# Rescheduling of an LightGCN scoring kernel: tile groups and stores, startup order, the item-degree broadcast, and the interleaving of propagation with scoring

A Trainium2 kernel in raw Bass, reviewed for correctness before it was run.

## The reference

~~~python
import numpy as np
import jax
import jax.numpy as jnp
def _softmax(x, axis=-1):
    return jax.nn.softmax(x, axis=axis)
def _gelu(x):
    return jax.nn.gelu(x, approximate=True)
def _silu(x):
    return jax.nn.silu(x)
def _sigmoid(x):
    return jax.nn.sigmoid(x)
def _layernorm(x, axis=-1, eps=1e-05):
    m = jnp.mean(x, axis=axis, keepdims=True)
    v = jnp.var(x, axis=axis, keepdims=True)
    return (x - m) / jnp.sqrt(v + eps)
def _scatter_add(tgt, idx, src, axis=0):
    return tgt.at[idx].add(src)
def _segment_sum(src, seg, n):
    return jax.ops.segment_sum(src, seg, n)
kernel_name = 'mk_rec_standalone_d1_rec_r8_f21417'
def setup_inputs(seed: int=0):
    np.random.seed(seed)
    _w = jnp.asarray
    def _rec_inputs():
        import jax
        import jax.numpy as jnp
        _rk = jax.random.key(seed)
        r_user_item_matrix = jax.random.uniform(jax.random.fold_in(_rk, 1), (2048, 750), jnp.float32, 0.0, 1)
        r_user_emb = -2.51807e-05 + 0.0199885 * jax.random.normal(jax.random.fold_in(_rk, 2), (2048, 64), jnp.float32)
        return (r_user_item_matrix, r_user_emb)
    r_user_item_matrix, r_user_emb = _rec_inputs()
    def _L0_rec_setup():
        import jax, jax.numpy as jnp
        import numpy as np
        U, I, F, H = (1000, 750, 128, 64)
        key = jax.random.key(seed)
        ks = jax.random.split(key, 7)
        return {'user_item_matrix': jax.random.uniform(ks[0], (U, I), dtype=jnp.float32), 'item_feature_matrix': jax.random.normal(ks[1], (I, F), dtype=jnp.float32), 'user_emb': jax.random.normal(ks[2], (U, H), dtype=jnp.float32) * 0.02, 'feat_w': jax.random.normal(ks[3], (F, H), dtype=jnp.float32) * (1.0 / np.sqrt(F)), 'feat_b': jax.random.normal(ks[4], (H,), dtype=jnp.float32) * 0.01, 'gcn_w': jax.random.normal(ks[5], (H, H), dtype=jnp.float32) * (1.0 / np.sqrt(H)), 'gcn_b': jax.random.normal(ks[6], (H,), dtype=jnp.float32) * 0.01}
    _L0_rec_all = _L0_rec_setup()
    _L0_rec_in = {k: v for k, v in _L0_rec_all.items() if k in ('item_feature_matrix', 'feat_w', 'feat_b', 'gcn_w', 'gcn_b')}
    del _L0_rec_all
    return {'r_user_item_matrix': r_user_item_matrix, 'r_user_emb': r_user_emb, 'L0_rec_item_feature_matrix': _L0_rec_in['item_feature_matrix'], 'L0_rec_feat_w': _L0_rec_in['feat_w'], 'L0_rec_feat_b': _L0_rec_in['feat_b'], 'L0_rec_gcn_w': _L0_rec_in['gcn_w'], 'L0_rec_gcn_b': _L0_rec_in['gcn_b']}
def reference(r_user_item_matrix, r_user_emb, L0_rec_item_feature_matrix, L0_rec_feat_w, L0_rec_feat_b, L0_rec_gcn_w, L0_rec_gcn_b):
    import jax
    import jax.numpy as jnp
    def _L0_rec_ref(user_item_matrix, item_feature_matrix, user_emb, feat_w, feat_b, gcn_w, gcn_b):
        import jax, jax.numpy as jnp
        import numpy as np
        U, I, F, H = (1000, 750, 128, 64)
        R = user_item_matrix
        d_u = jnp.clip(1.0 + R.sum(axis=1), 1e-08) ** (-0.5)
        d_i = jnp.clip(1.0 + R.sum(axis=0), 1e-08) ** (-0.5)
        item_feats = item_feature_matrix @ feat_w + feat_b
        fu = d_u[:, None] * user_emb
        fi = d_i[:, None] * item_feats
        support_u = d_u[:, None] * (fu + R @ fi)
        support_i = d_i[:, None] * (fi + R.T @ fu)
        user_out = support_u @ gcn_w + gcn_b
        item_out = support_i @ gcn_w + gcn_b
        return user_out @ item_out.T
    y = _L0_rec_ref(r_user_item_matrix, L0_rec_item_feature_matrix, r_user_emb, L0_rec_feat_w, L0_rec_feat_b, L0_rec_gcn_w, L0_rec_gcn_b)
    return y
_drawn_inputs = setup_inputs
def setup_inputs(seed=0):
    import zlib
    import numpy as np
    out = dict(_drawn_inputs(seed))
    spreads = {}
    factors = {}
    for name, (base, spread) in spreads.items():
        noise = np.random.default_rng([zlib.crc32(name.encode()), seed]).standard_normal(out[name].shape)
        drawn = base * np.exp(spread * noise) if base else spread * noise
        out[name] = jnp.asarray(drawn.astype(out[name].dtype))
    for name, factor in factors.items():
        out[name] = (out[name] * factor).astype(out[name].dtype)
    return out
~~~

## The kernel before

This version passed the check below.

~~~python
from contextlib import ExitStack
import concourse.bass as bass
from concourse import mybir
def lightgcn_scores(
    nc: bass.Bass,
    ratings: bass.AP,
    user_emb: bass.AP,
    user_emb_T: bass.AP,
    item_feat_T: bass.AP,
    small: bass.AP,
    scores: bass.AP,
):
    f32, f32r = mybir.dt.float32, mybir.dt.float32r
    ALU, ACT, AX = mybir.AluOpType, mybir.ActivationFunctionType, mybir.AxisListType
    P = 128
    USERS, ITEMS = ratings.shape
    H = user_emb.shape[1]
    TILES = USERS // P
    CHUNKS = 6
    IC = ITEMS // CHUNKS
    HALF = ITEMS // 2
    HPAD = HALF + 1
    UNITS = 4
    UW = USERS // UNITS // 2
    LOADS = [(0, 1), (1, 1)] + [(t, 2) for t in range(2, TILES, 2)]
    GROUPS = [(0, 1), (1, 1), (2, 2)] + [(t, 4) for t in range(4, TILES, 4)]
    NG = len(GROUPS)
    FLOOR = 1e-8
    R_dram = ratings.rearrange("(p t) i -> p t i", p=P)
    E_dram = user_emb.rearrange("(p t) h -> p t h", p=P)
    Y_dram = scores.rearrange("(p t) i -> p t i", p=P)
    def load_of(tile):
        return next(n for n, (t, k) in enumerate(LOADS) if t <= tile < t + k)
    with ExitStack() as ctx:
        def sb(name, shape, dt=f32):
            return ctx.enter_context(nc.sbuf_tensor(name, shape, dt))
        def sem(name):
            return ctx.enter_context(nc.semaphore(name))
        R = sb("R", [P, TILES, ITEMS])
        RT = sb("RT", [IC, CHUNKS, USERS])
        Y = sb("Y", [P, TILES, ITEMS])
        S = sb("S", [P, small.shape[1]])
        E = sb("E", [P, TILES, H])
        ET = sb("ET", [P, UNITS, UW])
        FT = sb("FT", [P, ITEMS])
        WD = sb("WD", [P, P])
        ident, WW, fwT = S[:, 0:P], S[:, P:2 * P], S[0:H, 2 * P:3 * P]
        gb, fb = S[:, 3 * P:3 * P + 1], S[0:H, 3 * P + 1:3 * P + 2]
        FW = sb("FW", [P, 2 * H])
        X = sb("X", [IC, CHUNKS, H])
        half_neg = sb("half_neg", [P, TILES])
        rsum = sb("rsum", [P, TILES])
        rdeg = sb("rdeg", [P, TILES])
        du = sb("du", [P, TILES])
        duE = sb("duE", [P, TILES, H])
        csum = sb("csum", [IC, CHUNKS, NG])
        cdeg = sb("cdeg", [IC, CHUNKS])
        cdeg1 = sb("cdeg1", [IC, CHUNKS])
        di = sb("di", [IC, CHUNKS])
        diX = sb("diX", [IC, CHUNKS, 2, H])
        DU = sb("DU", [P, UNITS, UW])
        DI = sb("DI", [P, 2, HALF])
        duT = sb("duT", [TILES, P])
        duET = sb("duET", [P, UNITS, UW])
        AG = sb("AG", [P, 2, HALF])
        us = sb("us", [P, 2, UW])
        vs = sb("vs", [P, 2, HALF])
        UO = sb("UO", [P, UNITS, 2, UW], f32r)
        Vh = sb("Vh", [P, 2, HPAD], f32r)
        Vl = sb("Vl", [P, 2, HPAD], f32r)
        PB = [ctx.enter_context(nc.psum_tensor(f"PB{i}", [P, 2, 512], f32)) for i in range(4)]
        s_load = [sem(f"s_load{n}") for n in range(len(LOADS))]
        s_small, s_feat, s_E, s_ET = (sem(f"s_{n}") for n in ("small", "feat", "E", "ET"))
        s_wd0, s_wd, s_exp, s_pads = sem("s_wd0"), sem("s_wd"), sem("s_exp"), sem("s_pads")
        s_fw_mm, s_fw, s_x_mm, s_x = (sem(f"s_{n}") for n in ("fw_mm", "fw", "x_mm", "x"))
        s_rsum, s_rdeg, s_du, s_duE = (sem(f"s_{n}") for n in ("rsum", "rdeg", "du", "duE"))
        s_T, s_RT = sem("s_T"), sem("s_RT")
        s_cdeg, s_di, s_diX = sem("s_cdeg"), sem("s_di"), sem("s_diX")
        s_duT_mm, s_duT, s_du_out, s_DU, s_duET = (sem(f"s_{n}") for n in ("duT_mm", "duT", "du_out", "DU", "duET"))
        s_DI_mm, s_DI = sem("s_DI_mm"), sem("s_DI")
        s_A, s_AG, s_V = sem("s_A"), sem("s_AG"), sem("s_V")
        s_B, s_us, s_uhi, s_ulo = (sem(f"s_{n}") for n in ("B", "us", "uhi", "ulo"))
        s_vs, s_vhi, s_vlo = (sem(f"s_{n}") for n in ("vs", "vhi", "vlo"))
        s_C, s_Y, s_stored = sem("s_C"), [sem("s_Y0"), sem("s_Y1")], sem("s_stored")
        du_dram = nc.dram_tensor("du_rows", (TILES, P), f32, kind="Internal").ap()
        block = ctx.enter_context(nc.Block())
        def by(t):
            return t % 2
        TURN = [1, 0, 1, 1] * 3 + [0, 1, 0, 1]
        def moved(t):
            return TURN[:t + 1].count(TURN[t])
        SCORES = (3, 0, 2)
        @block.sync
        def _(sp):
            sp.dma_start(S[:, :], small).then_inc(s_small, 16)
            sp.dma_start(FT[:, :], item_feat_T).then_inc(s_feat, 16)
            for n, (t, k) in enumerate(LOADS):
                sp.dma_start(R[:, t:t + k, :], R_dram[:, t:t + k, :]).then_inc(s_load[n], 16)
                if n == 1:
                    sp.dma_start(E[:, :, :], E_dram).then_inc(s_E, 16)
            sp.dma_start(ET[:, :, :], user_emb_T.rearrange("p (q n) -> p q n", q=UNITS)).then_inc(s_ET, 16)
            sp.wait_ge(s_duT, 1)
            sp.dma_start(du_dram, duT[:, :]).then_inc(s_du_out, 16)
            sp.wait_ge(s_du_out, 16)
            by_half = du_dram.rearrange("(q h j) p -> h q (j p)", q=UNITS, h=2)
            for h in range(2):
                sp.dma_start(DU[H * h:H * h + H, :, :],
                             by_half[h:h + 1].to_broadcast([H, UNITS, UW])).then_inc(s_DU, 16)
            for t in range(0, TILES, 2):
                for k in range(2):
                    if TURN[:t + 2].count(k):
                        sp.wait_ge(s_Y[k], TURN[:t + 2].count(k))
                sp.dma_start(Y_dram[:, t:t + 2, :], Y[:, t:t + 2, :]).then_inc(s_stored, 16)
            sp.wait_ge(s_stored, 16 * (TILES // 2))
        def move_scores(eng, copy, t):
            eng.wait_ge(s_C, t + 1)
            copy(Y[:, t, :].rearrange("p (b i) -> p b i", b=2),
                 PB[SCORES[t % 3]][:, :, 0:HALF]).then_inc(s_Y[TURN[t]], 1)
        @block.scalar
        def _(act):
            for g, (t, k) in enumerate(GROUPS):
                for c in range(CHUNKS):
                    act.wait_ge(s_T, CHUNKS * g + c + 1)
                    nc.scalar.activation(RT[:, c, t * P:(t + k) * P], PB[1 + c // 2][0:IC, c % 2, 0:k * P],
                                         ACT.Identity, accum_out=csum[:, c, g:g + 1]).then_inc(s_RT, 1)
            act.wait_ge(s_DI_mm, 1)
            nc.scalar.copy(DI[:, :, :], PB[3][:, :, 0:HALF]).then_inc(s_DI, 1)
            def user_high(q):
                act.wait_ge(s_us, q + 1)
                for h in range(2):
                    rows = slice(H * h, H * h + H)
                    nc.scalar.activation(UO[rows, q, h, :], us[rows, q % 2, :], ACT.Identity,
                                         bias=gb[rows, :]).then_inc(s_uhi, 1)
            user_high(0)
            act.wait_ge(s_A, 1)
            nc.scalar.copy(AG[:, 0, :], PB[0][:, 0, 0:HALF]).then_inc(s_AG, 1)
            for b in range(2):
                act.wait_ge(s_vs, b + 1)
                nc.scalar.activation(Vh[:, b, 0:HALF], vs[:, b, :], ACT.Identity, bias=gb[:, :]).then_inc(s_vhi, 1)
            for q in range(1, UNITS + 1):
                if q < UNITS:
                    user_high(q)
                for t in range(4 * q - 4, 4 * q):
                    if TURN[t] == 1:
                        move_scores(act, nc.scalar.copy, t)
        @block.gpsimd
        def _(pool):
            nc.gpsimd.memset(half_neg[:, :], -0.5).then_inc(s_exp, 1)
            nc.gpsimd.memset(WD[:, :], 0.0).then_inc(s_wd0, 1)
            pool.wait_ge(s_small, 16)
            pool.wait_ge(s_wd0, 1)
            for h in range(2):
                b = slice(H * h, H * h + H)
                nc.gpsimd.tensor_copy(WD[b, b], WW[b, b]).then_inc(s_wd, 1)
            pool.wait_ge(s_wd, 2)
            pool.wait_ge(s_exp, 1)
            pool.wait_ge(s_E, 16)
            for n, (t, k) in enumerate(LOADS):
                pool.wait_ge(s_rdeg, n + 1)
                if n >= 1:
                    pool.wait_ge(s_duE, n)
                nc.gpsimd.tensor_tensor(du[:, t:t + k], rdeg[:, t:t + k], half_neg[:, t:t + k],
                                        ALU.pow).then_inc(s_du, 1)
                pool.wait_ge(s_du, n + 1)
                nc.gpsimd.tensor_tensor(duE[:, t:t + k, :], E[:, t:t + k, :],
                                        du[:, t:t + k].unsqueeze(2).to_broadcast([P, k, H]),
                                        ALU.mult).then_inc(s_duE, 1)
            pool.wait_ge(s_duE, len(LOADS))
            pool.wait_ge(s_cdeg, 2)
            nc.gpsimd.tensor_tensor(di[:, :], cdeg1[:, :], half_neg[0:IC, 0:CHUNKS], ALU.pow).then_inc(s_di, 1)
            pool.wait_ge(s_di, 1)
            pool.wait_ge(s_ET, 16)
            pool.wait_ge(s_DU, 32)
            for q in range(UNITS):
                if q >= 1:
                    pool.wait_ge(s_duET, q)
                nc.gpsimd.tensor_tensor(duET[:, q, :], ET[:, q, :], DU[:, q, :], ALU.mult).then_inc(s_duET, 1)
        @block.vector
        def _(dve):
            nc.vector.memset(Vh[:, :, HALF:HPAD].bitcast(f32), 0.0).then_inc(s_pads, 1)
            nc.vector.memset(Vl[:, :, HALF:HPAD].bitcast(f32), 0.0).then_inc(s_pads, 1)
            def degrees(n):
                t, k = LOADS[n]
                dve.wait_ge(s_load[n], 16)
                nc.vector.reduce_sum(rsum[:, t:t + k], R[:, t:t + k, :], AX.X).then_inc(s_rsum, 1)
                dve.wait_ge(s_rsum, n + 1)
                nc.vector.tensor_scalar(rdeg[:, t:t + k], rsum[:, t:t + k], 1.0, FLOOR,
                                        ALU.add, ALU.max).then_inc(s_rdeg, 1)
            dve.wait_ge(s_fw_mm, 1)
            nc.vector.tensor_copy(FW[:, :], PB[0][:, 0, 0:2 * H]).then_inc(s_fw, 1)
            dve.wait_ge(s_fw, 1)
            dve.wait_ge(s_x_mm, 1)
            nc.vector.tensor_tensor(X[:, :, :], PB[0][0:IC, 1, 0:CHUNKS * H].rearrange("p (c h) -> p c h", c=CHUNKS),
                                    FW[0:IC, H:2 * H].unsqueeze(1).to_broadcast([IC, CHUNKS, H]),
                                    ALU.add).then_inc(s_x, 1)
            for n in range(len(LOADS)):
                degrees(n)
            dve.wait_ge(s_duT_mm, 1)
            nc.vector.tensor_copy(duT[:, :], PB[1][0:TILES, 0, 0:P]).then_inc(s_duT, 1)
            dve.wait_ge(s_RT, NG * CHUNKS)
            nc.vector.reduce_sum(cdeg[:, :], csum[:, :, :], AX.X).then_inc(s_cdeg, 1)
            dve.wait_ge(s_cdeg, 1)
            nc.vector.tensor_scalar(cdeg1[:, :], cdeg[:, :], 1.0, FLOOR, ALU.add, ALU.max).then_inc(s_cdeg, 1)
            dve.wait_ge(s_di, 1)
            dve.wait_ge(s_x, 1)
            for a in range(2):
                nc.vector.tensor_tensor(diX[:, :, a, :], X[:, :, :],
                                        di[:, :].unsqueeze(2).to_broadcast([IC, CHUNKS, H]),
                                        ALU.mult).then_inc(s_diX, 1)
            def user_scaled(q):
                dve.wait_ge(s_B, q + 1)
                if q == 0:
                    dve.wait_ge(s_DU, 32)
                if q >= 2:
                    dve.wait_ge(s_uhi, 2 * q - 2)
                nc.vector.tensor_tensor(us[:, q % 2, :], PB[1][:, q % 2, UW * (q // 2):UW * (q // 2) + UW],
                                        DU[:, q, :], ALU.mult).then_inc(s_us, 1)
            def user_low(q):
                dve.wait_ge(s_us, q + 1)
                for h in range(2):
                    dve.wait_ge(s_uhi, 2 * q + h + 1)
                    rows, other = slice(H * h, H * h + H), slice(H - H * h, 2 * H - H * h)
                    nc.vector.scalar_tensor_tensor(out=UO[other, q, h, :], in0=us[rows, q % 2, :],
                                                   scalar=gb[rows, :], in1=UO[rows, q, h, :].bitcast(f32),
                                                   op0=ALU.add, op1=ALU.subtract).then_inc(s_ulo, 1)
            user_scaled(0)
            dve.wait_ge(s_small, 16)
            user_low(0)
            dve.wait_ge(s_A, 1)
            nc.vector.tensor_copy(AG[:, 1, :], PB[0][:, 1, 0:HALF]).then_inc(s_AG, 1)
            dve.wait_ge(s_DI, 1)
            for b in range(2):
                dve.wait_ge(s_V, b + 1)
                nc.vector.tensor_tensor(vs[:, b, :], PB[2][:, b, 0:HALF], DI[:, b, :], ALU.mult).then_inc(s_vs, 1)
            for b in range(2):
                dve.wait_ge(s_vhi, b + 1)
                nc.vector.scalar_tensor_tensor(out=Vl[:, b, 0:HALF], in0=vs[:, b, :], scalar=gb[:, :],
                                               in1=Vh[:, b, 0:HALF].bitcast(f32),
                                               op0=ALU.add, op1=ALU.subtract).then_inc(s_vlo, 1)
            for q in range(1, UNITS + 1):
                if q < UNITS:
                    user_scaled(q)
                    user_low(q)
                for t in range(4 * q - 4, 4 * q):
                    if TURN[t] == 0:
                        move_scores(dve, nc.vector.tensor_copy, t)
        @block.tensor
        def _(pe):
            def transposes(g):
                t, k = GROUPS[g]
                for n in range(load_of(t), load_of(t + k - 1) + 1):
                    pe.wait_ge(s_load[n], 16)
                for c in range(CHUNKS):
                    if g >= 1:
                        pe.wait_ge(s_RT, CHUNKS * (g - 1) + c + 1)
                    for j in range(k):
                        last = nc.tensor.transpose(PB[1 + c // 2][0:IC, c % 2, j * P:(j + 1) * P],
                                                   R[:, t + j, c * IC:(c + 1) * IC], ident)
                    last.then_inc(s_T, 1)
            def aggregate(t):
                pe.wait_ge(s_duE, load_of(t + 1) + 1)
                for b in range(2):
                    for h in range(2):
                        last = nc.tensor.matmul(PB[0][H * h:H * h + H, b, 0:HALF], duE[:, t + h, :],
                                                R[:, t + h, b * HALF:(b + 1) * HALF],
                                                start=(t == 0), stop=(t == TILES - 2))
                if t == TILES - 2:
                    last.then_inc(s_A, 1)
            def propagate(q, chunks):
                out = PB[1][:, q % 2, UW * (q // 2):UW * (q // 2) + UW]
                for c in chunks:
                    for h in range(2):
                        u0 = (2 * q + h) * UW
                        nc.tensor.matmul(out[H * h:H * h + H, :], diX[:, c, 0, :], RT[:, c, u0:u0 + UW],
                                         start=(c == 0), stop=False, skip_group_check=True)
                if chunks[-1] == CHUNKS - 1:
                    pe.wait_ge(s_duET, q + 1)
                    nc.tensor.matmul(out, WD[:, :], duET[:, q, :], start=False, stop=True,
                                     skip_group_check=True).then_inc(s_B, 1)
            def score(t):
                q, h, j = t // 4, t // 2 % 2, t % 2
                pe.wait_ge(s_ulo, 2 * q + h + 1)
                if t >= 3:
                    pe.wait_ge(s_Y[TURN[t - 3]], moved(t - 3))
                for b in range(2):
                    for V in (Vh, Vl):
                        if t == 0:
                            pe.wait_ge(s_vhi if V is Vh else s_vlo, b + 1)
                        last = nc.tensor.matmul(PB[SCORES[t % 3]][:, b, 0:HPAD], UO[:, q, h, j * P:(j + 1) * P],
                                                V[:, b, :], start=(V is Vh), stop=(V is Vl))
                last.then_inc(s_C, 1)
            pe.wait_ge(s_small, 16)
            nc.tensor.matmul(PB[0][:, 0, 0:H], fwT, WW[0:H, 0:H], start=True, stop=True)
            nc.tensor.matmul(PB[0][:, 0, H:2 * H], fb.to_broadcast([H, P]), WW[0:H, 0:H], start=True,
                             stop=True).then_inc(s_fw_mm, 1)
            pe.wait_ge(s_feat, 16)
            pe.wait_ge(s_fw, 1)
            for c in range(CHUNKS):
                last = nc.tensor.matmul(PB[0][0:IC, 1, c * H:(c + 1) * H], FT[:, c * IC:(c + 1) * IC], FW[:, 0:H],
                                        start=True, stop=True)
            last.then_inc(s_x_mm, 1)
            transposes(0)
            transposes(1)
            transposes(2)
            pe.wait_ge(s_x, 1)
            aggregate(0)
            aggregate(2)
            transposes(3)
            aggregate(4)
            transposes(4)
            aggregate(6)
            transposes(5)
            pe.wait_ge(s_du, len(LOADS))
            pe.wait_ge(s_RT, CHUNKS * (NG - 1) + 1)
            nc.tensor.transpose(PB[1][0:TILES, 0, 0:P], du[:, :], ident).then_inc(s_duT_mm, 1)
            aggregate(8)
            aggregate(10)
            pe.wait_ge(s_di, 1)
            for c in range(CHUNKS):
                at = IC * (c % 3)
                last = nc.tensor.matmul(PB[3][:, c // 3, at:at + IC], di[:, c:c + 1].to_broadcast([IC, P]),
                                        ident[0:IC, 0:IC], start=True, stop=True)
            last.then_inc(s_DI_mm, 1)
            pe.wait_ge(s_diX, 2)
            for c in range(CHUNKS):
                at = IC * (c % 3)
                nc.tensor.matmul(PB[2][:, c // 3, at:at + IC],
                                 diX[:, c, :, :].rearrange("p a h -> p (a h)"),
                                 ident[0:IC, 0:IC], start=(c % 3 == 0), stop=False, skip_group_check=True)
            pe.wait_ge(s_duT, 1)
            pe.wait_ge(s_wd, 2)
            propagate(0, list(range(CHUNKS)))
            aggregate(12)
            aggregate(14)
            propagate(1, [0])
            pe.wait_ge(s_AG, 2)
            for b in range(2):
                nc.tensor.matmul(PB[2][:, b, 0:HALF], WW[:, :], AG[:, b, :], start=False, stop=True,
                                 skip_group_check=True).then_inc(s_V, 1)
            propagate(1, list(range(1, CHUNKS)))
            pe.wait_ge(s_pads, 2)
            pe.wait_ge(s_DI, 1)
            for q in range(UNITS):
                for k in range(4):
                    score(4 * q + k)
                    if q + 2 < UNITS:
                        if k == 0:
                            pe.wait_ge(s_us, q + 1)
                        propagate(q + 2, [[0, 1], [2], [3, 4], [5]][k])
def kernel(r_user_item_matrix, r_user_emb, L0_rec_item_feature_matrix, L0_rec_feat_w, L0_rec_feat_b,
           L0_rec_gcn_w, L0_rec_gcn_b):
    import numpy as np
    import concourse.bacc as bacc
    from concourse.bass_utils import run_bass_kernel_spmd
    ratings, emb, feats, feat_w, feat_b, gcn_w, gcn_b = (
        np.asarray(a) for a in (r_user_item_matrix, r_user_emb, L0_rec_item_feature_matrix, L0_rec_feat_w,
                                L0_rec_feat_b, L0_rec_gcn_w, L0_rec_gcn_b))
    users, items = ratings.shape
    hidden = emb.shape[1]
    emb_T = emb.reshape(128, 4, 2, 2, hidden).transpose(2, 4, 1, 3, 0).reshape(2 * hidden, users // 2)
    small = np.zeros((128, 3 * 128 + 2), dtype=ratings.dtype)
    small[:, 0:128] = np.eye(128)
    small[:, 128:256] = np.tile(gcn_w, (2, 2))
    small[0:hidden, 256:384] = feat_w.T
    small[:, 384] = np.tile(gcn_b, 2)
    small[0:hidden, 385] = feat_b
    arrays = {"ratings": ratings, "user_emb": emb, "user_emb_T": emb_T, "item_feat_T": feats.T, "small": small}
    arrays = {name: np.ascontiguousarray(a) for name, a in arrays.items()}
    nc = bacc.Bacc("TRN2", target_bir_lowering=False, num_devices=1)
    args = [nc.dram_tensor(name, a.shape, mybir.dt.from_np(a.dtype), kind="ExternalInput").ap()
            for name, a in arrays.items()]
    out = nc.dram_tensor("scores", (users, items), mybir.dt.float32, kind="ExternalOutput").ap()
    lightgcn_scores(nc, *args, out)
    result = run_bass_kernel_spmd(nc, [arrays], core_ids=[0])
    return result.results[0]["scores"]
~~~

## The change

The change shortens the critical path at both ends of the kernel. Rating loads start before the item features, the last transpose group is split in two, and the first and last score stores become single tiles. The item-degree broadcast moves from six PE matmuls and a ScalarE copy to one small transpose and a DRAM round trip. The scaled item block enters PSUM through PE transpose mode, and the remaining propagation work is spread between score tiles.

~~~diff
--- before.py
+++ after.py
@@ -22,10 +22,11 @@
     HPAD = HALF + 1
     UNITS = 4
     UW = USERS // UNITS // 2
     LOADS = [(0, 1), (1, 1)] + [(t, 2) for t in range(2, TILES, 2)]
-    GROUPS = [(0, 1), (1, 1), (2, 2)] + [(t, 4) for t in range(4, TILES, 4)]
+    GROUPS = [(0, 1), (1, 1), (2, 2), (4, 4), (8, 4), (12, 2), (14, 2)]
     NG = len(GROUPS)
+    STORES = [(0, 1), (1, 1)] + [(t, 2) for t in range(2, TILES - 2, 2)] + [(TILES - 2, 1), (TILES - 1, 1)]
     FLOOR = 1e-8
     R_dram = ratings.rearrange("(p t) i -> p t i", p=P)
     E_dram = user_emb.rearrange("(p t) h -> p t h", p=P)
     Y_dram = scores.rearrange("(p t) i -> p t i", p=P)
@@ -60,8 +61,9 @@
         diX = sb("diX", [IC, CHUNKS, 2, H])
         DU = sb("DU", [P, UNITS, UW])
         DI = sb("DI", [P, 2, HALF])
         duT = sb("duT", [TILES, P])
+        diT = sb("diT", [CHUNKS, IC])
         duET = sb("duET", [P, UNITS, UW])
         AG = sb("AG", [P, 2, HALF])
         us = sb("us", [P, 2, UW])
         vs = sb("vs", [P, 2, HALF])
@@ -76,13 +78,14 @@
         s_rsum, s_rdeg, s_du, s_duE = (sem(f"s_{n}") for n in ("rsum", "rdeg", "du", "duE"))
         s_T, s_RT = sem("s_T"), sem("s_RT")
         s_cdeg, s_di, s_diX = sem("s_cdeg"), sem("s_di"), sem("s_diX")
         s_duT_mm, s_duT, s_du_out, s_DU, s_duET = (sem(f"s_{n}") for n in ("duT_mm", "duT", "du_out", "DU", "duET"))
-        s_DI_mm, s_DI = sem("s_DI_mm"), sem("s_DI")
+        s_diT_mm, s_diT, s_di_out, s_DI = (sem(f"s_{n}") for n in ("diT_mm", "diT", "di_out", "DI"))
         s_A, s_AG, s_V = sem("s_A"), sem("s_AG"), sem("s_V")
         s_B, s_us, s_uhi, s_ulo = (sem(f"s_{n}") for n in ("B", "us", "uhi", "ulo"))
         s_vs, s_vhi, s_vlo = (sem(f"s_{n}") for n in ("vs", "vhi", "vlo"))
         s_C, s_Y, s_stored = sem("s_C"), [sem("s_Y0"), sem("s_Y1")], sem("s_stored")
+        di_dram = nc.dram_tensor("di_rows", (CHUNKS, IC), f32, kind="Internal").ap()
         du_dram = nc.dram_tensor("du_rows", (TILES, P), f32, kind="Internal").ap()
         block = ctx.enter_context(nc.Block())
         def by(t):
             return t % 2
@@ -92,27 +95,32 @@
         SCORES = (3, 0, 2)
         @block.sync
         def _(sp):
             sp.dma_start(S[:, :], small).then_inc(s_small, 16)
-            sp.dma_start(FT[:, :], item_feat_T).then_inc(s_feat, 16)
             for n, (t, k) in enumerate(LOADS):
                 sp.dma_start(R[:, t:t + k, :], R_dram[:, t:t + k, :]).then_inc(s_load[n], 16)
                 if n == 1:
                     sp.dma_start(E[:, :, :], E_dram).then_inc(s_E, 16)
+                    sp.dma_start(FT[:, :], item_feat_T).then_inc(s_feat, 16)
             sp.dma_start(ET[:, :, :], user_emb_T.rearrange("p (q n) -> p q n", q=UNITS)).then_inc(s_ET, 16)
             sp.wait_ge(s_duT, 1)
             sp.dma_start(du_dram, duT[:, :]).then_inc(s_du_out, 16)
             sp.wait_ge(s_du_out, 16)
             by_half = du_dram.rearrange("(q h j) p -> h q (j p)", q=UNITS, h=2)
             for h in range(2):
                 sp.dma_start(DU[H * h:H * h + H, :, :],
                              by_half[h:h + 1].to_broadcast([H, UNITS, UW])).then_inc(s_DU, 16)
-            for t in range(0, TILES, 2):
-                for k in range(2):
-                    if TURN[:t + 2].count(k):
-                        sp.wait_ge(s_Y[k], TURN[:t + 2].count(k))
-                sp.dma_start(Y_dram[:, t:t + 2, :], Y[:, t:t + 2, :]).then_inc(s_stored, 16)
-            sp.wait_ge(s_stored, 16 * (TILES // 2))
+            sp.wait_ge(s_diT, 1)
+            sp.dma_start(di_dram, diT[:, :]).then_inc(s_di_out, 16)
+            sp.wait_ge(s_di_out, 16)
+            sp.dma_start(DI[:, :, :], di_dram.rearrange("(o b c) i -> o b (c i)", o=1, b=2)
+                         .to_broadcast([P, 2, HALF])).then_inc(s_DI, 16)
+            for t, k in STORES:
+                for e in range(2):
+                    if TURN[:t + k].count(e):
+                        sp.wait_ge(s_Y[e], TURN[:t + k].count(e))
+                sp.dma_start(Y_dram[:, t:t + k, :], Y[:, t:t + k, :]).then_inc(s_stored, 16)
+            sp.wait_ge(s_stored, 16 * len(STORES))
         def move_scores(eng, copy, t):
             eng.wait_ge(s_C, t + 1)
             copy(Y[:, t, :].rearrange("p (b i) -> p b i", b=2),
                  PB[SCORES[t % 3]][:, :, 0:HALF]).then_inc(s_Y[TURN[t]], 1)
@@ -122,19 +130,17 @@
                 for c in range(CHUNKS):
                     act.wait_ge(s_T, CHUNKS * g + c + 1)
                     nc.scalar.activation(RT[:, c, t * P:(t + k) * P], PB[1 + c // 2][0:IC, c % 2, 0:k * P],
                                          ACT.Identity, accum_out=csum[:, c, g:g + 1]).then_inc(s_RT, 1)
-            act.wait_ge(s_DI_mm, 1)
-            nc.scalar.copy(DI[:, :, :], PB[3][:, :, 0:HALF]).then_inc(s_DI, 1)
             def user_high(q):
                 act.wait_ge(s_us, q + 1)
                 for h in range(2):
                     rows = slice(H * h, H * h + H)
                     nc.scalar.activation(UO[rows, q, h, :], us[rows, q % 2, :], ACT.Identity,
                                          bias=gb[rows, :]).then_inc(s_uhi, 1)
-            user_high(0)
             act.wait_ge(s_A, 1)
             nc.scalar.copy(AG[:, 0, :], PB[0][:, 0, 0:HALF]).then_inc(s_AG, 1)
+            user_high(0)
             for b in range(2):
                 act.wait_ge(s_vs, b + 1)
                 nc.scalar.activation(Vh[:, b, 0:HALF], vs[:, b, :], ACT.Identity, bias=gb[:, :]).then_inc(s_vhi, 1)
             for q in range(1, UNITS + 1):
@@ -185,16 +191,18 @@
                 nc.vector.reduce_sum(rsum[:, t:t + k], R[:, t:t + k, :], AX.X).then_inc(s_rsum, 1)
                 dve.wait_ge(s_rsum, n + 1)
                 nc.vector.tensor_scalar(rdeg[:, t:t + k], rsum[:, t:t + k], 1.0, FLOOR,
                                         ALU.add, ALU.max).then_inc(s_rdeg, 1)
+            degrees(0)
             dve.wait_ge(s_fw_mm, 1)
             nc.vector.tensor_copy(FW[:, :], PB[0][:, 0, 0:2 * H]).then_inc(s_fw, 1)
+            degrees(1)
             dve.wait_ge(s_fw, 1)
             dve.wait_ge(s_x_mm, 1)
             nc.vector.tensor_tensor(X[:, :, :], PB[0][0:IC, 1, 0:CHUNKS * H].rearrange("p (c h) -> p c h", c=CHUNKS),
                                     FW[0:IC, H:2 * H].unsqueeze(1).to_broadcast([IC, CHUNKS, H]),
                                     ALU.add).then_inc(s_x, 1)
-            for n in range(len(LOADS)):
+            for n in range(2, len(LOADS)):
                 degrees(n)
             dve.wait_ge(s_duT_mm, 1)
             nc.vector.tensor_copy(duT[:, :], PB[1][0:TILES, 0, 0:P]).then_inc(s_duT, 1)
             dve.wait_ge(s_RT, NG * CHUNKS)
@@ -206,8 +214,12 @@
             for a in range(2):
                 nc.vector.tensor_tensor(diX[:, :, a, :], X[:, :, :],
                                         di[:, :].unsqueeze(2).to_broadcast([IC, CHUNKS, H]),
                                         ALU.mult).then_inc(s_diX, 1)
+            dve.wait_ge(s_diT_mm, 1)
+            nc.vector.tensor_copy(diT[:, :], PB[3][0:CHUNKS, 1, 0:IC]).then_inc(s_diT, 1)
+            dve.wait_ge(s_A, 1)
+            nc.vector.tensor_copy(AG[:, 1, :], PB[0][:, 1, 0:HALF]).then_inc(s_AG, 1)
             def user_scaled(q):
                 dve.wait_ge(s_B, q + 1)
                 if q == 0:
                     dve.wait_ge(s_DU, 32)
@@ -225,11 +237,9 @@
                                                    op0=ALU.add, op1=ALU.subtract).then_inc(s_ulo, 1)
             user_scaled(0)
             dve.wait_ge(s_small, 16)
             user_low(0)
-            dve.wait_ge(s_A, 1)
-            nc.vector.tensor_copy(AG[:, 1, :], PB[0][:, 1, 0:HALF]).then_inc(s_AG, 1)
-            dve.wait_ge(s_DI, 1)
+            dve.wait_ge(s_DI, 16)
             for b in range(2):
                 dve.wait_ge(s_V, b + 1)
                 nc.vector.tensor_tensor(vs[:, b, :], PB[2][:, b, 0:HALF], DI[:, b, :], ALU.mult).then_inc(s_vs, 1)
             for b in range(2):
@@ -292,16 +302,16 @@
             pe.wait_ge(s_small, 16)
             nc.tensor.matmul(PB[0][:, 0, 0:H], fwT, WW[0:H, 0:H], start=True, stop=True)
             nc.tensor.matmul(PB[0][:, 0, H:2 * H], fb.to_broadcast([H, P]), WW[0:H, 0:H], start=True,
                              stop=True).then_inc(s_fw_mm, 1)
+            transposes(0)
+            transposes(1)
             pe.wait_ge(s_feat, 16)
             pe.wait_ge(s_fw, 1)
             for c in range(CHUNKS):
                 last = nc.tensor.matmul(PB[0][0:IC, 1, c * H:(c + 1) * H], FT[:, c * IC:(c + 1) * IC], FW[:, 0:H],
                                         start=True, stop=True)
             last.then_inc(s_x_mm, 1)
-            transposes(0)
-            transposes(1)
             transposes(2)
             pe.wait_ge(s_x, 1)
             aggregate(0)
             aggregate(2)
@@ -309,45 +319,43 @@
             aggregate(4)
             transposes(4)
             aggregate(6)
             transposes(5)
+            aggregate(8)
+            transposes(6)
+            aggregate(10)
             pe.wait_ge(s_du, len(LOADS))
             pe.wait_ge(s_RT, CHUNKS * (NG - 1) + 1)
             nc.tensor.transpose(PB[1][0:TILES, 0, 0:P], du[:, :], ident).then_inc(s_duT_mm, 1)
-            aggregate(8)
-            aggregate(10)
+            aggregate(12)
             pe.wait_ge(s_di, 1)
-            for c in range(CHUNKS):
-                at = IC * (c % 3)
-                last = nc.tensor.matmul(PB[3][:, c // 3, at:at + IC], di[:, c:c + 1].to_broadcast([IC, P]),
-                                        ident[0:IC, 0:IC], start=True, stop=True)
-            last.then_inc(s_DI_mm, 1)
+            nc.tensor.transpose(PB[3][0:CHUNKS, 1, 0:IC], di[:, :], ident[0:IC, 0:IC]).then_inc(s_diT_mm, 1)
+            aggregate(14)
             pe.wait_ge(s_diX, 2)
             for c in range(CHUNKS):
                 at = IC * (c % 3)
-                nc.tensor.matmul(PB[2][:, c // 3, at:at + IC],
-                                 diX[:, c, :, :].rearrange("p a h -> p (a h)"),
-                                 ident[0:IC, 0:IC], start=(c % 3 == 0), stop=False, skip_group_check=True)
+                nc.tensor.matmul(PB[2][:, c // 3, at:at + IC], diX[:, c, :, :].rearrange("p a h -> p (a h)"),
+                                 ident[0:IC, 0:IC], start=(c % 3 == 0), stop=False, is_transpose=True,
+                                 skip_group_check=True)
             pe.wait_ge(s_duT, 1)
             pe.wait_ge(s_wd, 2)
-            propagate(0, list(range(CHUNKS)))
-            aggregate(12)
-            aggregate(14)
-            propagate(1, [0])
             pe.wait_ge(s_AG, 2)
             for b in range(2):
                 nc.tensor.matmul(PB[2][:, b, 0:HALF], WW[:, :], AG[:, b, :], start=False, stop=True,
                                  skip_group_check=True).then_inc(s_V, 1)
-            propagate(1, list(range(1, CHUNKS)))
+            propagate(0, list(range(CHUNKS)))
+            propagate(1, list(range(4)))
+            pe.wait_ge(s_diT, 1)
             pe.wait_ge(s_pads, 2)
-            pe.wait_ge(s_DI, 1)
-            for q in range(UNITS):
-                for k in range(4):
-                    score(4 * q + k)
-                    if q + 2 < UNITS:
-                        if k == 0:
-                            pe.wait_ge(s_us, q + 1)
-                        propagate(q + 2, [[0, 1], [2], [3, 4], [5]][k])
+            BETWEEN = [(1, [4, 5]), (2, [0]), (2, [1]), (2, [2, 3]),
+                       (2, [4, 5]), (3, [0]), (3, [1]), (3, [2]), (3, [3]), (3, [4, 5])]
+            for t in range(TILES):
+                score(t)
+                if t < len(BETWEEN):
+                    q, chunks = BETWEEN[t]
+                    if chunks[0] == 0 and q >= 2:
+                        pe.wait_ge(s_us, q - 1)
+                    propagate(q, chunks)
 def kernel(r_user_item_matrix, r_user_emb, L0_rec_item_feature_matrix, L0_rec_feat_w, L0_rec_feat_b,
            L0_rec_gcn_w, L0_rec_gcn_b):
     import numpy as np
     import concourse.bacc as bacc
~~~

## The check

The check is the build for the chip, then a run in the instruction-level simulator with its race detector on. The run must end, and the outputs must be finite and agree with the reference within bounds. The ways it can end:

A. it passes
B. a data race: two accesses to the same memory (SBUF, PSUM or DRAM) that nothing orders, a PSUM bank conflict among them
C. a semaphore race: a wait that different increments can meet, or an increment or clear that is not ordered with a wait and can change what the wait sees
D. deadlock or hang: instructions wait on each other for ever, whether the build finds the cycle, the simulator stops, or the run times out
E. NaN or inf turns up in an output or on the way
F. wrong values: finite, but they differ from the reference by more than the check allows
G. a read of memory that was never written or still holds another tile's data, or an access out of bounds
H. the build refuses the kernel: no space, an operand or instruction that the hardware rules do not allow, or a check of the builder such as low-precision accumulation
I. the chip stops the program with an error

## The review, before the run

Sizes: TILES=16, CHUNKS=6, IC=125, HALF=375, UW=256, NG=7, nine LOADS, ten STORES. PSUM is PB0 to PB3, two banks each.

**Least trusted: the transpose-mode group in PB2.** Six matmuls with `start=(c % 3 == 0), stop=False, is_transpose=True` seed each bank, and `WW` is then added with `start=False`.
- Chunk 0 (or 3) clears the bank's bits. The next two land on clear columns and overwrite.
- The sum survives only if a transpose sets written-bits. The Trainium skill's PSUM page says an fp32 transpose did set them, while bf16 and fp8 outputs did not. Everything here is fp32.
- The page's pairing rule for narrow elements does not apply to the 125-column runs.
- Operands are [125,128] and [125,125], giving [128,125], the same orientation as `nc.tensor.transpose`.
- Residual risk: the simulator may model the bits differently, or the builder may object to the flags.

**DI through DRAM.**
- The transpose into `PB[3][0:CHUNKS, 1, 0:IC]` follows `s_di`, which implies `s_RT` ≥ 42, so ScalarE has finished with that bank.
- DVE copies it to `diT`. SP waits for `s_diT`, writes `di_dram`, waits for `s_di_out` ≥ 16, then loads DI. DVE waits for `s_DI` ≥ 16.
- `"(o b c) i -> o b (c i)"` gives [1,2,375] with c=3, so half b holds chunks 3b to 3b+2, matching the old layout. The broadcast has the same form as the DU one.
- PB3 is next written by `score(0)`, behind `pe.wait_ge(s_diT, 1)`.

**PB0.** The FW bank is read before `s_fw` and the X bank before `s_x`; PE waits for both before `aggregate(0)`. AG is read after `s_A`: ScalarE takes bank 0, DVE bank 1. `s_AG` ≥ 2 precedes `score(1)`.

**PB1.**
- The du transpose waits for `s_RT` ≥ 37, which is group 6 chunk 0, the owner of bank 0. `propagate(0)` waits for `s_duT`.
- Unit 1 uses bank 1, unit 2 bank 0 columns 256–511, unit 3 bank 1 columns 256–511.
- Before a new `start=True` clears a bank, `pe.wait_ge(s_us, q - 1)` requires 1 for unit 2 and 2 for unit 3, so the earlier unit has been read.
- DVE reads unit 1 while PE writes unit 2, and unit 2 while PE writes unit 3. The banks always differ.

**PB2.** DVE reads bank b after `s_V` ≥ b+1, while PE may be in the other bank. `score(2)` follows the `s_vhi` ≥ 2 wait of `score(0)`, which implies both `vs` reads.

**Deadlock.**
- `BETWEEN` covers unit 1 chunks 4–5 and all chunks of units 2 and 3. `s_B` reaches 2, 3 and 4 after scores 0, 4 and 9. Scores 4, 8 and 12 need `s_ulo` 3, 5 and 7, so each unit ends in time.
- `score(0)` needs only unit 0 and V, both finished before DVE and ScalarE block on unit 1.
- `score(7)` needs ScalarE's fourth move, which follows `user_high(2)` and so needs `s_B` = 3, already posted. `score(11)` needs the seventh move behind `user_high(3)` and `s_B` = 4, posted after score 9.
- ScalarE now copies AG before `user_high(0)`. This is required, since PE waits for `s_AG` before `propagate(0)`.
- At startup, `degrees(0)` and `degrees(1)` need only loads 0 and 1 and `s_fw_mm`. FT is queued on SP before any wait.

**Counts.**
- `s_T` and `s_RT` reach 42, matching `NG * CHUNKS`, and `csum` has seven written columns.
- STORES covers tiles 0–15 once. Its waits count moves per engine on separate semaphores, and the final wait is 160 for ten DMAs.
- `s_DU` is waited on only at its total of 32.

**Other reuse.** `us` is guarded against ScalarE's reads by `s_uhi` ≥ 2q−2, and PE's reads of UO follow `s_ulo`. RT is ordered before propagation through `s_RT`, `s_cdeg` and `s_di`.

**Space and numerics.** `diT` adds 500 bytes to about 203,000 per partition, under roughly 208 KiB. The arithmetic is unchanged apart from exact moves of `di` and `diX`.

Chances: A 85%, B 3%, C 1%, D 2%, E 1%, F 4%, G 1%, H 3%, I 0%.
Forecast: A.

## The result

The version passed the check.

## Why

The version passed, so every chain below held in that run. No run leaves a part out; each "slip" is reasoned from the code and not run.

**Seed in PB2.** Six matmuls with `start=(c % 3 == 0), stop=False, is_transpose=True` place the scaled item block in two banks. `WW` with `AG` is then added with `start=False`.
- Chunks 0 and 3 clear their bank's written-bits. The other chunks land on clear, disjoint columns and overwrite.
- The addition works only if these transposes set the bits. The Trainium skill's page "PSUM — Partial Sum Buffer" reports that an fp32 transpose set them and that bf16 and fp8 outputs did not. The seed's operands and its PSUM tile are fp32.
- With unset bits, `WW` would have overwritten the seed. From the input scales, the lost `fi` term is about 0.03, about as large as `R.T @ fu`. Scaled by `d_i` again it is near 0.001 beside a `gcn_b` near 0.01, so the item vectors would shift by roughly a tenth. The bound is not shown, so the pass suggests that the bits were set but does not prove it.
- A 2-byte seed is the slip to fear.

**AG before unit 0.** On PE, `pe.wait_ge(s_AG, 2)` now stands before `propagate(0, list(range(CHUNKS)))`, which posts the first `s_B`.
- ScalarE copies its half of AG before `user_high(0)`, and DVE copies its half before `user_scaled(0)`. Both wait for `s_A`, which `aggregate(14)` posts earlier on PE, and the waits ahead of them on their own engines do not depend on `s_AG` or `s_B`.
- Had DVE kept its copy after `user_scaled(0)`, DVE would wait for `s_B` while PE waited for `s_AG`. Had ScalarE kept `user_high(0)` first, ScalarE would wait for `s_us`, which hangs on the same `s_B`. Either is a deadlock.

**DI through DRAM.** The chain is `s_diT_mm`, `s_diT`, `s_di_out` at 16, then `dve.wait_ge(s_DI, 16)`.
- SP waits for the write before it issues the read of `di_dram`. The skill's page "DMA: Bandwidth & Descriptors" says that sharing a queue does not order the two.
- The old threshold of 1 on `s_DI` fitted a compute increment. Kept for a DMA, it could have passed before the data landed.
- `"(o b c) i -> o b (c i)"` puts chunks 3b to 3b+2 in half b, as the replaced matmuls did.

**PB1 across units.**
- Unit 2 reopens bank 0 and unit 3 bank 1. `pe.wait_ge(s_us, q - 1)` asks for 1 and 2, so the previous unit in that bank has been read.
- While DVE reads one unit, PE fills the next one in the other bank.

**Score loop.**
- `s_B` reaches 2, 3 and 4 after scores 0, 4 and 9.
- `score(3)` needs ScalarE's first move, behind `user_high(1)`. `score(7)` needs its fourth, behind `user_high(2)`. `score(11)` needs its seventh, behind `user_high(3)`. In each case the required `s_B` was posted earlier on PE.
- Moving unit 2's last chunks to after `score(7)` would have closed a cycle.

**PB3.** `s_di` implies `s_RT` at 42, so ScalarE has left the bank before the `di` transpose. `score(0)` follows `pe.wait_ge(s_diT, 1)`. The chain from `s_DI` through `s_vs` to `s_vhi` orders it as well.

**Counts.** Seven groups of six chunks give 42. `csum` is sized by `NG`, and DVE waits for `NG * CHUNKS`. `STORES` has ten entries covering each tile once, and the last wait is for 160.

**Not settled:** the size of the error, the bound itself, whether the schedule is faster, and which waits are redundant.

## On a chip

The measurement cited above has an fp32 transpose setting the written-bits on trn2, but nothing shown runs this exact sequence on a chip, with unstarted transposes followed by an accumulating matmul. If the bits stayed clear there, the item term would be lost without an error. Speed on the chip is likewise not shown.

## The review in hindsight

The forecast was right. The deciding step was to name the transpose-mode seed as the place of least trust and rest it on dtype, with a residual risk stated: "The sum survives only if a transpose sets written-bits", with every tile involved fp32. The second was to see that ScalarE's AG copy must precede `user_high(0)` under the new PE order (the review does not say the same of DVE's copy, which is equally required), and to follow `score(7)` and `score(11)` back to the `s_B` increments already posted.

One statement is too broad: "The arithmetic is unchanged apart from exact moves of `di` and `diX`." Splitting the group `(12, 4)` into `(12, 2)` and `(14, 2)` gives `csum` seven partial sums in place of six, so the item degrees are added in a different order. That can change only rounding, and it did not affect the verdict.

## What to carry to other kernels

When an accumulation's first write is switched from a plain matmul to a PE transpose, check the element size: on trn2 an fp32 transpose was measured to set the written-bits, while bf16 and fp8 outputs did not. When a wait moves earlier on one engine, move its producers on the other engines ahead of anything that depends on what comes after that wait. When a value that came from a compute engine now comes from a DMA, raise the wait to the full count, 16 for each DMA that increments that semaphore, and order a DRAM write before its read by the completion semaphore.
